# A change to a kernel

A Trainium2 kernel in raw Bass. Each change is traced through the code before it is run; then its result is given, and at the end why.

## The inputs

The reference program's inputs, by name, type and shape:

~~~text
L0_attn_x: float32 [8, 512, 512]
L0_attn_W_DQ: float32 [128, 512]
L0_attn_W_UQ: float32 [2048, 128]
L0_attn_W_QR: float32 [1024, 128]
L0_attn_W_DKV: float32 [128, 512]
L0_attn_W_UK: float32 [2048, 128]
L0_attn_W_UV: float32 [2048, 128]
L0_attn_W_KR: float32 [64, 512]
L0_attn_W_O: float32 [512, 2048]
L0_ffn_gate_w: float32 [8, 512]
L0_ffn_W: float32 [512, 512]
L0_ffn_atoms: float32 [64, 4096]
L0_ffn_expert_atom_weights: float32 [8, 64]
L0_ffn_importance: float32 [8, 4096]
L0_ffn_mask_idx: int32 [4096]
L0_c: float32 [8, 512]
L0_wmod: float32 [512, 3072]
~~~

## The kernel

This version passes the check below. Parts that the changes do not touch are left out, as marked.

~~~python
from contextlib import ExitStack
import concourse.bass as bass
from concourse import mybir
F32 = mybir.dt.float32
F32R = mybir.dt.float32r
I32 = mybir.dt.int32
U32 = mybir.dt.uint32
ALU = mybir.AluOpType
ACT = mybir.ActivationFunctionType
AX = mybir.AxisListType
B, S, D = 8, 512, 512
H, DH, DR, L = 16, 128, 64, 128
P = 128
NT = S // P
KT = D // P
E, NS, NA = 8, 4096, 64
ST = NS // P
NPAIR = H // 2
# ... lines 19 to 22 left out
SCAT_B = ST // B
GROUPS = [[(0, 0)], [(1, 0), (3, S - P)], [(2, 0)]]
GCOLS = [S, S, S - 2 * P]
GOFF = [0, S, 2 * S]
PCOLS = sum(GCOLS)
PE_ORDER = [(0, 0, 0), (1, 1, 0), (1, 3, S - P), (2, 2, 0)]
STEPS = 4
NEWTON = 3 + 3 * STEPS
def linker(eng, semaphore, base, apart=None):
    count = [0]
# ... lines 33 to 39 stand in the diff
def build(nc, x, wd, wuq, wuk, wuv, wqr, wo, gate, w, atoms, eaw, imp, idx_col, idx_row, c, wmod, consts, out):
    ctx = ExitStack()
    with ctx:
        def sb(name, shape, dt=F32):
            return ctx.enter_context(nc.sbuf_tensor(name, shape, dt))
        def sem(name):
            return ctx.enter_context(nc.semaphore(name))
        head_w = nc.dram_tensor("head_w", [H, P, 4, P], F32, kind="Internal").ap()
        gates_d = nc.dram_tensor("gates_d", [B, 2 * D], F32, kind="Internal").ap()
        x1_d = nc.dram_tensor("x1_d", [B * S, D], F32, kind="Internal").ap()
# ... lines 50 to 57 left out
        ow = take(2 * H * D).rearrange("p (s h n) -> p s h n", s=2, h=H)
# ... lines 59 to 67 left out
        h1r = arena[:, 2 * H * D:2 * H * D + 2 * KT * S].rearrange("p (s k n) -> p s k n", s=2, k=KT)
# ... lines 69 to 74 left out
        ident, ones, later = con[:, 4, 0:P], con[:, 4, P:2 * P], con[:, 4, 2 * P:3 * P]
        iota8, trash = con[:, 4, 3 * P:3 * P + 8], con[:, 4, 3 * P + 8:3 * P + 9]
        work = sb("work", [P, 3 * NT * D])
        xb, xn, acc = (work[:, n * NT * D:(n + 1) * NT * D].rearrange("p (t n) -> p t n", t=NT) for n in range(3))
        rows = work[:, NT * D:3 * NT * D].bitcast(I32)
        rawf = work[:, NT * D:2 * NT * D].rearrange("p (u n) -> p u n", u=2)
        mrow, mrow2 = work[0:B, 2 * NT * D:2 * NT * D + 2 * D], work[0:B, 2 * NT * D + 2 * D:3 * NT * D]
# ... lines 82 to 95 left out
        modT = sb("modT", [P, 4, KT, B])
        modb = sb("modb", [P, 4, KT])
        gate_sb = sb("gate_sb", [P, KT, E])
        cT = sb("cT", [P, 4, KT, B])
        atoms_sb = wdr_f = None
        went = sb("went", [P, ST, E])
        went2 = sb("went2", [P, ST, E])
        wcur = sb("wcur", [P, SCAT_B, E])
# ... lines 104 to 106 left out
        sidx = sb("sidx", [P, 4, ST], I32)
        sidf = sb("sidf", [P, 5, ST])
        dest = sb("dest", [P, ST], U32)
        dcur = sb("dcur", [P, SCAT_B], U32)
        eq = attn32[:, :].rearrange("p (u a n) -> p u a n", u=2, a=2)
# ... lines 112 to 118 left out
        sig = clipped[:, 0:3 * ST * E].rearrange("p (a t e) -> p a t e", a=3, e=E)
        ps = ctx.enter_context(nc.psum_tensor("ps", [P, 8, S], F32))
        SC = [ps[:, 0, :], ps[:, 1, :], ps[:, 2, :]]
        QP, RP, VP, LP, OP = ps[:, 3, :], ps[:, 4, :], ps[:, 5, :], ps[:, 6, :], ps[:, 7, :]
        names = """con_in c_in wd_in wd_hi wd_lo g_in silu_e silu mod_in modT_mm modT_ev row_mm row_ev gates_out
            raw_in setA setB set_hi set_lo set_out
            eaw_in at_in at_mm imp_in imp_e sm_e sm sm_tr smT_ev ent idx_in rows_in eq eq_mm dest zero_set zero_out scat cur later x1g
            x_in ga_in modb norm tr h1_ev h1_hi h1_lo cq_mm ck_mm kr_mm cq_hi cq_lo ck_hi ck32 ck_lo ckt_mm ckt_hi ckt_lo kr_t kr_hi kr_lo
            q_mm qr_mm q_hi q_lo qr_t qr_hi qr_lo s_mm s_clip e32 e_hi e_lo pv_mm l_mm rec v_norm a_hi a_lo o_mm o_add acc0 x1 x1_out
# ... lines 128 to 133 stand in the diff
        block = ctx.enter_context(nc.Block())
        x_t = x.rearrange("(b t p) d -> b p t d", t=NT, p=P)
        x1_t = x1_d.rearrange("(b t p) d -> b p t d", t=NT, p=P)
        x1_tile = x1_d.rearrange("(n p) d -> n p d", p=P)
        out_tile = out.rearrange("(n p) d -> n p d", p=P)
        wmod_t = wmod.rearrange("(k p) (g n) -> g p k n", p=P, g=6)
        wuq_t, wuk_t, wuv_t = (a.rearrange("(h d) l -> h d l", d=DH) for a in (wuq, wuk, wuv))
        wo_t = wo.rearrange("(h d) n -> h d n", d=DH)
        table_k = table_d[0:D * D, :].rearrange("(k p r) e -> k p (r e)", k=KT, p=P)
        xt = [xb[:, u, :] for u in range(2)]
        xnt = [xb[:, 2 + u, :] for u in range(2)]
        yt = [xn[:, u, :] for u in range(2)]
        accE = [xn[:, 2 + u, :] for u in range(2)]
        tab = work[:, NT * D:3 * NT * D]
        wrow = clipped[:, 0:D]
        ewf = big[:, :].rearrange("p (u n) -> p u n", u=4)[:, 0:2, :]
# ... lines 150 to 155 stand in the diff
            sp.dma_start(sig[:, 0, :, :].rearrange("p t e -> p (t e)"), imp).then_inc(s["imp_in"], 16)
            sp.dma_start(atoms_sb, atoms[:, 0:NS // 2]).then_inc(s["at_in"], 16)
# ... lines 158 to 189 stand in the diff
            sp.wait_ge(s["gates_out"], 16)
# ... lines 191 to 200 stand in the diff
                    for j in range(2):
# ... lines 202 to 253 stand in the diff
                    h = b * H + p * 2
                    low_rope(h, 0)
                    low_attn(h - 2, 0)
                    low_rope(h + 1, 1)
# ... lines 258 to 269 stand in the diff
            act.wait_ge(s["c_in"], 16)
            act.activation(cT[:, 1, :, :], cT[:, 0, :, :], ACT.Exp, scale=-1.0).then_inc(s["silu_e"], 1)
# ... lines 272 to 317 stand in the diff
                high_query(h + 1, 1)
                exps(h, 0)
                high_query(h + 2, 0)
                exps(h + 1, 1)
                high_attn(h, 0)
                with act.Fori(1, NPAIR - 1) as p:
                    h = b * H + p * 2
# ... lines 325 to 329 left out
                    high_attn(h, 0)
                h = b * H + (H - 2)
                high_query(h + 1, 1)
                exps(h, 0)
                high_attn(h - 1, 1)
                exps(h + 1, 1)
                high_attn(h, 0)
# ... lines 337 to 356 stand in the diff
            def split3(o, wgt, act_, first=True, last=True):
                pe.matmul(o, wgt(0), act_(0), start=first, stop=False)
# ... lines 359 to 379 stand in the diff
                    for k in range(KT):
                        mm = pe.matmul((QP, RP)[g // 3][0:B, :], cT[:, 3, k, :], xb[:, k, :], start=(k == 0), stop=(k == KT - 1))
                else:
                    n = g if g < 2 else g - 1
                    for m in range(KT):
                        for k in range(KT):
# ... lines 386 to 414 stand in the diff
                    keys = slice(i * P, (i + 1) * P)
                    split3(o, lambda k: ckT[:, k, keys], lambda k: qs[:, parity, k, i * P:S], last=False)
# ... lines 417 to 426 stand in the diff
                for n, (g, i, c0) in enumerate(PE_ORDER):
                    cols = slice(GOFF[g] + c0, GOFF[g] + c0 + S - i * P)
                    for k in range(2):
                        mm = pe.matmul(LP[:, i * P:S], onesr, prob[:, parity, k, cols], start=(n == 0 and k == 0), stop=(n == 3 and k == 1))
# ... lines 431 to 444 stand in the diff
                        mm = pe.transpose(bank[:, t * P:(t + 1) * P], xn[:, t, k * P:(k + 1) * P], ident)
                    mm.then_inc(s["tr"], 1)
                banks = [QP, RP, VP, LP]
# ... lines 448 to 474 stand in the diff
                    pair = b * NPAIR + p
                    queries(h + 1, 1, pair)
                    for g in range(3):
                        scores(h, 0, g)
                    values(h - 1, 1)
                    queries(h + 2, 0, pair + 1)
                    for g in range(3):
                        scores(h + 1, 1, g)
                        project(pair - 1, p - 1, g)
                    project(pair - 1, p - 1, 3)
                    values(h, 0)
                h = b * H + (H - 2)
                pair = b * NPAIR + (NPAIR - 1)
                queries(h + 1, 1, pair)
                for g in range(3):
                    scores(h, 0, g)
                values(h - 1, 1)
                for g in range(3):
                    scores(h + 1, 1, g)
                    project(pair - 1, NPAIR - 2, g)
                project(pair - 1, NPAIR - 2, 3)
                values(h, 0)
# ... lines 497 to 524 stand in the diff
                            mm.then_inc(s["e_mm"], 1)
        @block.vector
        def _(dve):
            V = nc.vector
            link = linker(dve, s["ch0"], 0)
            dve.wait_ge(s["con_in"], 16)
            V.tensor_copy(onesr, ones).then_inc(s["ones_r"], 1)
# ... lines 532 to 546 stand in the diff
            link(V.tensor_scalar(sidx[:, 2, :], sidx[:, 0, :], COL_BITS, None, ALU.logical_shift_right))
            link(V.tensor_tensor(sidx[:, 3, :], sidx[:, 1, :], sidx[:, 2, :], ALU.bitwise_or))
            link(V.tensor_copy(sidf[:, 0, :], sidx[:, 3, :]))
# ... lines 550 to 565 stand in the diff
            link(V.tensor_scalar(sidf[:, 3, :], sidf[:, 2, :], 0.0, None, ALU.is_gt))
            link(V.tensor_scalar(sidf[:, 2, :], sidf[:, 0, :], trash, None, ALU.subtract))
# ... lines 568 to 580 stand in the diff
            for n, bank in enumerate((QP, RP)):
                row, aux = mrow[:, n * D:(n + 1) * D], mrow2[:, n * D:(n + 1) * D]
                link(V.tensor_scalar(row, bank[0:B, :], 0.0, 2.0, ALU.is_ge, ALU.mult))
                link(V.tensor_scalar(row, row, 1.0, None, ALU.subtract))
# ... lines 585 to 595 stand in the diff
                bits = nr.bitcast(I32)
                link(V.tensor_scalar(v, mv[:, t0:t0 + n, 1], EPS, None, ALU.add))
                link(V.tensor_scalar(bits[:, 2, t0:t0 + n], bits[:, 0, t0:t0 + n], 1, None, ALU.logical_shift_right))
                link(V.tensor_scalar(bits[:, 1, t0:t0 + n], bits[:, 2, t0:t0 + n], -1.0, float(0x5F3759DF), ALU.mult, ALU.add))
                for step in range(STEPS):
                    link(V.scalar_tensor_tensor(out=a, in0=y, scalar=-0.5, in1=y, op0=ALU.mult, op1=ALU.mult))
                    link(V.tensor_tensor(a, a, v, ALU.mult))
# ... lines 603 to 617 stand in the diff
                                                 in1=bound[:, 0:n], op0=ALU.max, op1=ALU.min)
# ... lines 619 to 634 stand in the diff
            with dve.Fori(0, B) as b:
                link = linker(dve, s["ch1"], b * K1, apart)
                V.tensor_copy(modb[:, :, :], modT[:, :, :, b]).then_inc(s["modb"], 1)
                dve.wait_ge(s["x_in"], b * 16 + 16)
                for t in range(NT):
                    link(V.bn_stats(st6[:, t, :], xb[:, t, :]))
                    link(V.bn_aggr(mv[:, t, :], st6[:, t, :]))
                inverse_root(link, 0, NT)
# ... lines 643 to 661 stand in the diff
                low_query(h, 0)
                rotate(h + 1)
                low_query(h + 1, 1)
                for g in range(3):
                    clip(h, g)
                for g in range(3):
                    low_prob(h, 0, g)
                rotate(h + 2)
                low_query(h + 2, 0)
                for g in range(3):
                    clip(h + 1, g)
# ... lines 673 to 679 stand in the diff
                    pair = b * NPAIR + p
                    rotate(h + 1)
                    low_query(h + 1, 1)
                    for g in range(3):
                        clip(h, g)
                    for g in range(3):
# ... lines 686 to 689 left out
                    for g in range(3):
                        clip(h + 1, g)
                        add_out(pair - 1, g)
                    for g in range(3):
                        low_prob(h + 1, 1, g)
                    add_out(pair - 1, 3)
                    normalise(h)
                h = b * H + (H - 2)
                pair = b * NPAIR + (NPAIR - 1)
# ... lines 699 to 705 left out
                for g in range(3):
                    clip(h + 1, g)
                    add_out(pair - 1, g)
                for g in range(3):
                    low_prob(h + 1, 1, g)
                add_out(pair - 1, 3)
                normalise(h)
                normalise(h + 1)
# ... lines 714 to 732 stand in the diff
                V.tensor_copy(modb[:, :, :], modT[:, :, :, b]).then_inc(s["modb2"], 1)
                dve.wait_ge(s["gb_in"], b * 16 + 16)
                apart(dve)
                with dve.Fori(0, NT // 2) as m:
                    for u in range(2):
                        t = b * NT + m * 2 + u
                        link = linker(dve, s["ch2"], t * K2, apart)
                        dve.wait_ge(s["xt_in"], (b * NT + m * 2) * 16 + 32)
                        link(V.bn_stats(st6[:, u, :], xt[u]))
# ... lines 742 to 773 stand in the diff
    import numpy as np
    import concourse.bacc as bacc
    from concourse.bass_utils import run_bass_kernel_spmd as run
    def g(name):
        return np.asarray(inputs[name])
    def rope_rows(a):
# ... lines 780 to 798 left out
    wqr = g("L0_attn_W_QR").reshape(H, DR, L)
    wqr = np.concatenate([wqr, rope_rows(wqr)], axis=1).transpose(0, 2, 1)
    idx = g("L0_ffn_mask_idx")
    arrays = {
        "x": g("L0_attn_x").reshape(B * S, D), "wd": wd, "wuq": g("L0_attn_W_UQ"), "wuk": g("L0_attn_W_UK"), "wuv": g("L0_attn_W_UV"),
        "wqr": wqr, "wo": g("L0_attn_W_O").T, "gate": g("L0_ffn_gate_w").T, "w": g("L0_ffn_W").T, "atoms": g("L0_ffn_atoms"),
        "eaw": g("L0_ffn_expert_atom_weights"),
        "imp": g("L0_ffn_importance").reshape(E, ST, P).transpose(2, 1, 0).reshape(P, ST * E),
        "idx_col": idx.reshape(ST, P).T, "idx_row": idx, "c": g("L0_c").T, "wmod": g("L0_wmod"), "consts": consts,
# ... lines 808 to 811 left out
    args.append(nc.dram_tensor("out_0", (B * S, D), F32, kind="ExternalOutput").ap())
    build(nc, *args)
    r = run(nc, [arrays], core_ids=[0])
    return r.results[0]["out_0"].reshape(B, S, D)
~~~

## The check

Each version is built for the chip and then run in the instruction-level simulator with its race detector on. The run must end, and the outputs must be finite and agree with the reference within bounds. A version can fail by a data race, a semaphore race, a deadlock, NaN or inf, wrong values, a read of memory that it has not written, or a refusal by the build. The simulator fills memory that was never written with NaN and refuses most reads of bytes that still belong to an earlier tile.

## Change 1, to the kernel above

~~~diff
--- before.py
+++ after.py
@@ -33,7 +33,7 @@
     def link(ins):
         count[0] += 1
         ins.then_inc(semaphore, 1)
-        eng.wait_ge(semaphore, base + count[0])
+        eng.wait_ge(semaphore, base + (count[0] + 1))
         if apart:
             apart(eng)
     return link
@@ -128,6 +128,9 @@
             ch0 ch1 ch2 tab_in w_in ew_f ew_hi ew_lo gb_in modb2 xt_in xnorm2 tr2 h_ev h_hi h_lo lg_mm lg_d lg_e gates
             passed e_mm e_acc y y_out ones_r""".split()
         s = {n: sem(n) for n in names}
+        counters = [n for n in names if not n.endswith(("_in", "_out")) and n not in ("scat", "passed")]
+        def need(eng, name, n):
+            eng.wait_ge(s[name], n + 1)
         def apart(eng):
             eng.sem_inc(s["passed"], 1)
         w_slot = [sem("head_w_in0"), sem("head_w_in1")]
@@ -150,6 +153,8 @@
         @block.sync
         def _(sp):
             sp.dma_start(con[:, :, :], consts).then_inc(s["con_in"], 16)
+            for name in counters:
+                sp.sem_inc(s[name], 1)
             sp.dma_start(smx[:, 0, :], eaw).then_inc(s["eaw_in"], 16)
             sp.dma_start(sidx[:, 0, :], idx_col).then_inc(s["idx_in"], 16)
             sp.dma_start(rows, idx_row.partition_broadcast(P)).then_inc(s["rows_in"], 16)
@@ -158,32 +163,32 @@
             sp.dma_start(cT[:, 0, :, :], c.rearrange("(k p) b -> p k b", p=P)).then_inc(s["c_in"], 16)
             sp.dma_start(wdraw, wd.rearrange("(k p) g n -> p k g n", p=P)).then_inc(s["wd_in"], 16)
             sp.dma_start(gate_sb[:, :, :], gate.rearrange("(k p) e -> p k e", p=P)).then_inc(s["g_in"], 16)
-            sp.wait_ge(s["zero_set"], 1)
+            need(sp, "zero_set", 1)
             for k in range(KT):
                 sp.dma_start(table_k[k].rearrange("p (r n) -> p r n", n=S),
                              recip.rearrange("p (r n) -> p r n", r=1).broadcast_to([P, E, S])).then_inc(s["zero_out"], 16)
             sp.dma_start(table_d[D * D:D * D + P, :], recip[:, 0:E]).then_inc(s["zero_out"], 16)
-            sp.wait_ge(s["at_mm"], 1)
+            need(sp, "at_mm", 1)
             sp.dma_start(atoms_sb, atoms[:, NS // 2:NS]).then_inc(s["at_in"], 16)
-            sp.wait_ge(s["at_mm"], 2)
+            need(sp, "at_mm", 2)
             for g in range(6):
                 if g:
-                    sp.wait_ge(s["modT_mm"], g)
+                    need(sp, "modT_mm", g)
                 sp.dma_start(xb, wmod_t[g]).then_inc(s["mod_in"], 16)
-            sp.wait_ge(s["row_ev"], 2)
+            need(sp, "row_ev", 2)
             sp.dma_start(gates_d, mrow).then_inc(s["gates_out"], 16)
-            sp.wait_ge(s["dest"], 1)
+            need(sp, "dest", 1)
             def head_raw(h, u, stored):
                 for n, src in enumerate((wuq_t, wuk_t, wuv_t)):
                     sp.dma_start(rawf[:, u, n * L:(n + 1) * L], src[h]).then_inc(s["raw_in"], 16)
                 sp.dma_start(rawf[:, u, 3 * L:3 * L + D], wo_t[h]).then_inc(s["raw_in"], 16)
                 sp.dma_start(rawf[:, u, 3 * L + D:4 * L + D], wqr[h]).then_inc(s["raw_in"], 16)
             with sp.Fori(0, H) as h:
-                sp.wait_ge(s["set_hi"], h * 3)
-                sp.wait_ge(s["set_lo"], h * 3)
+                need(sp, "set_hi", h * 3)
+                need(sp, "set_lo", h * 3)
                 head_raw(h, 0, None)
-                sp.wait_ge(s["set_hi"], h * 3 + 3)
-                sp.wait_ge(s["set_lo"], h * 3 + 3)
+                need(sp, "set_hi", h * 3 + 3)
+                need(sp, "set_lo", h * 3 + 3)
                 sp.dma_start(head_w[h], wstage.bitcast(F32)).then_inc(s["set_out"], 16)
                 sp.wait_ge(s["set_out"], h * 16 + 16)
                 apart(sp)
@@ -191,10 +196,10 @@
             for slot in range(2):
                 sp.dma_start(hw[:, slot].bitcast(F32), head_w[slot]).then_inc(w_slot[slot], 16)
             def next_weights(used, head, slot):
-                sp.wait_ge(s["qr_mm"], used)
+                need(sp, "qr_mm", used)
                 sp.dma_start(hw[:, slot].bitcast(F32), head_w[head]).then_inc(w_slot[slot], 16)
             with sp.Fori(0, B) as b:
-                sp.wait_ge(s["x1"], b)
+                need(sp, "x1", b)
                 sp.dma_start(xb, x_t[b]).then_inc(s["x_in"], 16)
                 sp.dma_start(grow[:, :], gates_d[b, 0:D].partition_broadcast(P)).then_inc(s["ga_in"], 16)
                 with sp.Fori(0, NPAIR - 1) as p:
@@ -202,52 +207,51 @@
                         next_weights(b * H + p * 2 + (j + 1), p * 2 + (j + 2), j)
                 for j in range(2):
                     next_weights(b * H + (H - 1 + j), j, j)
-                sp.wait_ge(s["x1"], b + 1)
+                need(sp, "x1", b + 1)
                 sp.dma_start(x1_t[b], acc).then_inc(s["x1_out"], 16)
             sp.wait_ge(s["x1_out"], B * 16)
             for slot in range(2):
                 sp.wait_ge(w_slot[slot], 16 * (B * NPAIR + 1))
             sp.wait_ge(s["scat"], 16 * ST)
             with sp.Fori(0, KT) as k:
-                sp.wait_ge(s["ew_lo"], k * E)
+                need(sp, "ew_lo", k * E)
                 sp.dma_start(tab, table_k[k]).then_inc(s["tab_in"], 16)
                 sp.dma_start(wrow, w.rearrange("(k p) n -> k p n", p=P)[k]).then_inc(s["w_in"], 16)
-            sp.wait_ge(s["ew_lo"], KT * E)
+            need(sp, "ew_lo", KT * E)
             with sp.Fori(0, B) as b:
-                sp.wait_ge(s["y"], b * NT)
+                need(sp, "y", b * NT)
                 sp.dma_start(grow[:, :], gates_d[b, D:2 * D].partition_broadcast(P)).then_inc(s["gb_in"], 16)
                 with sp.Fori(0, NT // 2) as m:
-                    sp.wait_ge(s["y"], b * NT + m * 2)
+                    need(sp, "y", b * NT + m * 2)
                     for u in range(2):
                         sp.dma_start(xt[u], x1_tile[b * NT + m * 2 + u]).then_inc(s["xt_in"], 16)
                     for u in range(2):
-                        sp.wait_ge(s["y"], b * NT + m * 2 + (u + 1))
+                        need(sp, "y", b * NT + m * 2 + (u + 1))
                         sp.dma_start(out_tile[b * NT + m * 2 + u], yt[u]).then_inc(s["y_out"], 16)
+                    sp.wait_ge(s["y_out"], (b * NT + m * 2 + 2) * 16)
             sp.wait_ge(s["y_out"], 16 * B * NT)
         @block.gpsimd
         def _(pool):
             pool.memset(recip[:, :], 0.0).then_inc(s["zero_set"], 1)
             pool.wait_ge(s["zero_out"], 16 * (KT + 1))
-            pool.wait_ge(s["dest"], 1)
+            need(pool, "dest", 1)
             pool.wait_ge(s["gates_out"], 16)
             def low_rope(head, parity):
-                pool.wait_ge(s["qr_hi"], head + 1)
+                need(pool, "qr_hi", head + 1)
                 pool.tensor_tensor(qs[:, parity, 3, :], qrot, qs[:, parity, 2, :].bitcast(F32), ALU.subtract).then_inc(s["qr_lo"], 1)
             def low_attn(head, j):
-                pool.wait_ge(s["a_hi"], head + 1)
+                need(pool, "a_hi", head + 1)
                 pool.tensor_tensor(attn[:, j, 1, :], attn32[:, :], attn[:, j, 0, :].bitcast(F32), ALU.subtract).then_inc(s["a_lo"], 1)
+            pool.memset(acc, 0.0).then_inc(s["acc0"], 1)
             with pool.Fori(0, B) as b:
-                pool.wait_ge(s["x1_out"], b * 16)
-                apart(pool)
-                pool.memset(acc, 0.0).then_inc(s["acc0"], 1)
                 pool.tensor_copy(dcur[:, :], dest[:, bass.ds(b * SCAT_B, SCAT_B)]).then_inc(s["cur"], 1)
                 pool.tensor_copy(wcur[:, :, :], went2[:, bass.ds(b * SCAT_B, SCAT_B), :]).then_inc(s["cur"], 1)
-                pool.wait_ge(s["cur"], b * 2 + 2)
+                need(pool, "cur", b * 2 + 2)
                 for n in range(SCAT_B):
-                    pool.wait_ge(s["scat"], (b * SCAT_B + n) * 16)
-                    apart(pool)
                     pool.indirect_dma_start(table_d, bass.IndirectOffsetOnAxis(ap=dcur[:, n:n + 1], axis=0), wcur[:, n, :], None,
                                             compute_op=ALU.add).then_inc(s["scat"], 16)
+                    pool.wait_ge(s["scat"], (b * SCAT_B + (n + 1)) * 16)
+                    apart(pool)
                 low_rope(b * H, 0)
                 low_rope(b * H + 1, 1)
                 with pool.Fori(1, NPAIR) as p:
@@ -258,12 +262,14 @@
                     low_attn(h - 1, 1)
                 low_attn(b * H + (H - 2), 0)
                 low_attn(b * H + (H - 1), 1)
-                pool.wait_ge(s["scat"], (b * SCAT_B + SCAT_B) * 16)
+                pool.wait_ge(s["x1_out"], b * 16 + 16)
+                apart(pool)
+                pool.memset(acc, 0.0).then_inc(s["acc0"], 1)
         @block.scalar
         def _(act):
             def copy(dst, src, done):
                 act.activation(dst, src, ACT.Copy).then_inc(s[done], 1)
-            act.wait_ge(s["sm"], 1)
+            need(act, "sm", 1)
             act.activation(smx[:, 1, :], smx[:, 0, :], ACT.Exp, bias=sms[:, 0:1], accum_out=sms[:, 1:2]).then_inc(s["sm_e"], 1)
             act.wait_ge(s["imp_in"], 16)
             act.activation(sig[:, 1, :, :], sig[:, 0, :, :], ACT.Exp, scale=-1.0).then_inc(s["imp_e"], 1)
@@ -272,46 +278,45 @@
             act.wait_ge(s["wd_in"], 16)
             copy(wdr[:, 0], wdraw, "wd_hi")
             with act.Fori(0, H) as h:
-                act.wait_ge(s["set_out"], h * 16)
                 act.wait_ge(s["raw_in"], h * 80 + 80)
                 copy(wstage[:, 2, :], rawf[:, 0, 3 * L + D:4 * L + D], "set_hi")
-                act.wait_ge(s["setA"], h + 1)
+                need(act, "setA", h + 1)
                 copy(wstage[:, 0, :], QP[:, 0:P], "set_hi")
-                act.wait_ge(s["setB"], h + 1)
+                need(act, "setB", h + 1)
                 act.activation(ow[:, 0, h, :], RP, ACT.Copy).then_inc(s["set_hi"], 1)
             def high_query(head, parity):
-                act.wait_ge(s["q_mm"], head + 1)
+                need(act, "q_mm", head + 1)
                 copy(qs[:, parity, 0, :], QP, "q_hi")
-                act.wait_ge(s["qr_t"], head + 1)
+                need(act, "qr_t", head + 1)
                 copy(qs[:, parity, 2, :], qrot, "qr_hi")
             def exps(head, parity):
                 for g in range(3):
                     cols = slice(GOFF[g], GOFF[g] + GCOLS[g])
-                    act.wait_ge(s["s_clip"], head * 3 + (g + 1))
+                    need(act, "s_clip", head * 3 + (g + 1))
                     act.activation(expo[:, cols], clipped[:, cols], ACT.Exp, scale=SCALE).then_inc(s["e32"], 1)
                     act.activation(prob[:, parity, 0, cols], clipped[:, cols], ACT.Exp, scale=SCALE).then_inc(s["e_hi"], 1)
             def high_attn(head, j):
-                act.wait_ge(s["v_norm"], head + 1)
+                need(act, "v_norm", head + 1)
                 copy(attn[:, j, 0, :], attn32[:, :], "a_hi")
             with act.Fori(0, B) as b:
                 for k in range(KT):
-                    act.wait_ge(s["tr"], b * KT + (k + 1))
+                    need(act, "tr", b * KT + (k + 1))
                     if k == 0:
-                        act.wait_ge(s["modb"], b + 1)
-                        act.wait_ge(s["h1_lo"], b * KT)
+                        need(act, "modb", b + 1)
+                        need(act, "h1_lo", b * KT)
                     act.activation(h1[:, k, :], [SC[0], SC[1], SC[2], OP][k], ACT.Identity,
                                    bias=modb[:, 0, k:k + 1], scale=modb[:, 1, k:k + 1]).then_inc(s["h1_ev"], 1)
-                    act.wait_ge(s["h1_ev"], b * KT + (k + 1))
+                    need(act, "h1_ev", b * KT + (k + 1))
                     copy(h1r[:, 0, k, :], h1[:, k, :], "h1_hi")
-                act.wait_ge(s["cq_mm"], b + 1)
+                need(act, "cq_mm", b + 1)
                 copy(cq[:, 0, :], QP, "cq_hi")
-                act.wait_ge(s["ck_mm"], b + 1)
+                need(act, "ck_mm", b + 1)
                 copy(ckT[:, 0, :], RP, "ck_hi")
-                act.wait_ge(s["ck_hi"], b + 1)
+                need(act, "ck_hi", b + 1)
                 copy(ckv32, RP, "ck32")
-                act.wait_ge(s["ckt_mm"], b + 1)
+                need(act, "ckt_mm", b + 1)
                 act.activation(ck[:, 0, :, :], LP.rearrange("p (t n) -> p t n", t=NT), ACT.Copy).then_inc(s["ckt_hi"], 1)
-                act.wait_ge(s["kr_t"], b + 1)
+                need(act, "kr_t", b + 1)
                 copy(kr[:, 0, :], krot1, "kr_hi")
                 h = b * H
                 high_query(h, 0)
@@ -337,20 +342,20 @@
                 high_attn(h + 1, 1)
             with act.Fori(0, KT) as k:
                 for e in range(E):
-                    act.wait_ge(s["ew_f"], k * E + (e + 1))
+                    need(act, "ew_f", k * E + (e + 1))
                     act.activation(ew[:, 0, k, e, :], ewf[:, e % 2, :], ACT.Copy).then_inc(s["ew_hi"], 1)
             with act.Fori(0, B) as b:
-                act.wait_ge(s["modb2"], b + 1)
+                need(act, "modb2", b + 1)
                 with act.Fori(0, NT // 2) as m:
                     for u in range(2):
                         t = b * NT + m * 2 + u
-                        act.wait_ge(s["tr2"], t + 1)
+                        need(act, "tr2", t + 1)
                         for k in range(KT):
                             act.activation(hT[:, u, k, :], ps[:, 6, k * P:(k + 1) * P], ACT.Identity,
                                            bias=modb[:, 2, k:k + 1], scale=modb[:, 3, k:k + 1]).then_inc(s["h_ev"], 1)
-                        act.wait_ge(s["h_ev"], t * KT + KT)
+                        need(act, "h_ev", t * KT + KT)
                         act.activation(hTr[:, u, 0, :, :], hT[:, u, :, :], ACT.Copy).then_inc(s["h_hi"], 1)
-                        act.wait_ge(s["lg_d"], t + 1)
+                        need(act, "lg_d", t + 1)
                         act.activation(gw[:, u, 1:2], gw[:, u, 0:1], ACT.Exp).then_inc(s["lg_e"], 1)
         @block.tensor
         def _(pe):
@@ -359,21 +364,21 @@
                 pe.matmul(o, wgt(1), act_(0), start=False, stop=False)
                 return pe.matmul(o, wgt(0), act_(1), start=False, stop=last)
             pe.wait_ge(s["con_in"], 16)
-            pe.wait_ge(s["sm"], 2)
+            need(pe, "sm", 2)
             pe.transpose(VP[0:NA, 0:E], smx[:, 2, :], ident[0:E, 0:E]).then_inc(s["sm_tr"], 1)
-            pe.wait_ge(s["smT_ev"], 1)
+            need(pe, "smT_ev", 1)
             for half in range(2):
                 pe.wait_ge(s["at_in"], 16 * (half + 1))
                 for n in range(ST // 2):
                     t = half * (ST // 2) + n
                     mm = pe.matmul(SC[0][:, t * E:(t + 1) * E], atoms_sb[:, n * P:(n + 1) * P], smT[:, :], start=True, stop=True)
                 mm.then_inc(s["at_mm"], 1)
-            pe.wait_ge(s["ent"], 1)
+            need(pe, "ent", 1)
             with pe.Fori(0, ST // 2) as m:
                 for u in range(2):
-                    pe.wait_ge(s["eq"], m * 2 + (u + 1))
+                    need(pe, "eq", m * 2 + (u + 1))
                     pe.matmul(SC[1 + u][:, bass.ds(m * E, E)], eq[:, u, 0, :], went[:, m * 2 + u, :], start=True, stop=True).then_inc(s["eq_mm"], 1)
-            pe.wait_ge(s["silu"], 1)
+            need(pe, "silu", 1)
             for g in range(6):
                 pe.wait_ge(s["mod_in"], 16 * (g + 1))
                 if g in (2, 5):
@@ -386,29 +391,29 @@
                             mm = pe.matmul(VP[:, (n * KT + m) * B:(n * KT + m + 1) * B], xb[:, k, m * P:(m + 1) * P], cT[:, 3, k, :],
                                            start=(k == 0), stop=(k == KT - 1))
                 mm.then_inc(s["modT_mm"], 1)
-            pe.wait_ge(s["row_ev"], 2)
+            need(pe, "row_ev", 2)
             with pe.Fori(0, H) as h:
                 pe.wait_ge(s["raw_in"], h * 80 + 80)
-                pe.wait_ge(s["set_hi"], h * 3)
-                pe.wait_ge(s["set_lo"], h * 3)
+                need(pe, "set_hi", h * 3)
+                need(pe, "set_lo", h * 3)
                 pe.matmul(QP[:, 0:P], rawf[:, 0, 0:L], rawf[:, 0, L:2 * L], start=True, stop=True).then_inc(s["setA"], 1)
                 pe.matmul(RP, rawf[:, 0, 2 * L:3 * L], rawf[:, 0, 3 * L:3 * L + D], start=True, stop=True).then_inc(s["setB"], 1)
-            pe.wait_ge(s["set_hi"], 3 * H)
-            pe.wait_ge(s["set_lo"], 3 * H)
-            pe.wait_ge(s["wd_lo"], 1)
-            pe.wait_ge(s["ones_r"], 1)
+            need(pe, "set_hi", 3 * H)
+            need(pe, "set_lo", 3 * H)
+            need(pe, "wd_lo", 1)
+            need(pe, "ones_r", 1)
             def queries(head, parity, nw):
                 pe.wait_ge(w_slot[parity], nw * 16 + 16)
-                pe.wait_ge(s["q_hi"], head)
-                pe.wait_ge(s["q_lo"], head)
+                need(pe, "q_hi", head)
+                need(pe, "q_lo", head)
                 split3(QP, lambda i: hw[:, parity, i, :], lambda i: cq[:, i, :]).then_inc(s["q_mm"], 1)
-                pe.wait_ge(s["qr_t"], head)
+                need(pe, "qr_t", head)
                 split3(RP, lambda i: hw[:, parity, 2 + i, :], lambda i: cq[:, i, :]).then_inc(s["qr_mm"], 1)
             def scores(head, parity, g):
                 if g == 0:
-                    pe.wait_ge(s["q_lo"], head + 1)
-                    pe.wait_ge(s["qr_lo"], head + 1)
-                pe.wait_ge(s["s_clip"], head * 3)
+                    need(pe, "q_lo", head + 1)
+                    need(pe, "qr_lo", head + 1)
+                need(pe, "s_clip", head * 3)
                 for i, c0 in GROUPS[g]:
                     n = S - i * P
                     o = SC[g][:, c0:c0 + n]
@@ -417,10 +422,10 @@
                     mm = split3(o, lambda k: kr[:, k, keys], lambda k: qs[:, parity, 2 + k, i * P:S], first=False)
                 mm.then_inc(s["s_mm"], 1)
             def values(head, parity):
-                pe.wait_ge(s["v_norm"], head)
+                need(pe, "v_norm", head)
                 for n, (g, i, c0) in enumerate(PE_ORDER):
                     if n != 2:
-                        pe.wait_ge(s["e_lo"], head * 3 + (g + 1))
+                        need(pe, "e_lo", head * 3 + (g + 1))
                     cols = slice(GOFF[g] + c0, GOFF[g] + c0 + S - i * P)
                     mm = split3(VP[:, i * P:S], lambda k: ck[:, k, i, :], lambda k: prob[:, parity, k, cols], first=(n == 0), last=(n == 3))
                 mm.then_inc(s["pv_mm"], 1)
@@ -431,14 +436,14 @@
                 mm.then_inc(s["l_mm"], 1)
             def project(pair, p, t):
                 if t == 0:
-                    pe.wait_ge(s["a_lo"], pair * 2 + 2)
-                pe.wait_ge(s["o_add"], pair * NT + t)
+                    need(pe, "a_lo", pair * 2 + 2)
+                need(pe, "o_add", pair * NT + t)
                 for j in range(2):
                     mm = split3(OP, lambda k: attn[:, j, k, t * P:(t + 1) * P], lambda k: ow[:, k, p * 2 + j, :], first=(j == 0), last=(j == 1))
                 mm.then_inc(s["o_mm"], 1)
             with pe.Fori(0, B) as b:
-                pe.wait_ge(s["norm"], b * NT + NT)
-                pe.wait_ge(s["o_add"], b * (NPAIR * NT))
+                need(pe, "norm", b * NT + NT)
+                need(pe, "o_add", b * (NPAIR * NT))
                 for k in range(KT):
                     bank = [SC[0], SC[1], SC[2], OP][k]
                     for t in range(NT):
@@ -448,27 +453,27 @@
                 for g, done in enumerate(("cq_mm", "ck_mm", "kr_mm", "kr_mm")):
                     for k in range(KT):
                         if g == 0:
-                            pe.wait_ge(s["h1_lo"], b * KT + (k + 1))
+                            need(pe, "h1_lo", b * KT + (k + 1))
                         mm = split3(banks[g], lambda i: wdr[:, i, k, g, :], lambda i: h1r[:, i, k, :], first=(k == 0), last=(k == KT - 1))
                     mm.then_inc(s[done], 1)
-                pe.wait_ge(s["ck32"], b + 1)
-                pe.wait_ge(s["kr_t"], b + 1)
+                need(pe, "ck32", b + 1)
+                need(pe, "kr_t", b + 1)
                 for t in range(NT):
                     mm = pe.transpose(LP[:, t * P:(t + 1) * P], ckv32[:, t * P:(t + 1) * P], ident)
                 mm.then_inc(s["ckt_mm"], 1)
-                pe.wait_ge(s["cq_lo"], b + 1)
-                pe.wait_ge(s["ck_lo"], b + 1)
+                need(pe, "cq_lo", b + 1)
+                need(pe, "ck_lo", b + 1)
                 nw = b * NPAIR
                 h = b * H
                 queries(h, 0, nw)
                 queries(h + 1, 1, nw)
-                pe.wait_ge(s["kr_lo"], b + 1)
+                need(pe, "kr_lo", b + 1)
                 for g in range(3):
                     scores(h, 0, g)
                 queries(h + 2, 0, nw + 1)
                 for g in range(3):
                     scores(h + 1, 1, g)
-                pe.wait_ge(s["ckt_lo"], b + 1)
+                need(pe, "ckt_lo", b + 1)
                 values(h, 0)
                 with pe.Fori(1, NPAIR - 1) as p:
                     h = b * H + p * 2
@@ -497,28 +502,28 @@
                 values(h + 1, 1)
                 for t in range(NT):
                     project(pair, NPAIR - 1, t)
-            pe.wait_ge(s["ew_lo"], KT * E)
-            pe.wait_ge(s["ew_hi"], KT * E)
+            need(pe, "ew_lo", KT * E)
+            need(pe, "ew_hi", KT * E)
             pe.wait_ge(s["g_in"], 16)
             with pe.Fori(0, B) as b:
                 with pe.Fori(0, NT // 2) as m:
                     for u in range(2):
                         t = b * NT + m * 2 + u
-                        pe.wait_ge(s["xnorm2"], t + 1)
-                        pe.wait_ge(s["h_ev"], t * KT)
+                        need(pe, "xnorm2", t + 1)
+                        need(pe, "h_ev", t * KT)
                         for k in range(KT):
                             mm = pe.transpose(ps[:, 6, k * P:(k + 1) * P], xnt[u][:, k * P:(k + 1) * P], ident)
                         mm.then_inc(s["tr2"], 1)
-                        pe.wait_ge(s["h_lo"], t + 1)
-                        pe.wait_ge(s["gates"], t)
+                        need(pe, "h_lo", t + 1)
+                        need(pe, "gates", t)
                         for k in range(KT):
                             mm = pe.matmul(ps[:, 7, 0:E], hT[:, u, k, :], gate_sb[:, k, :], start=(k == 0), stop=(k == KT - 1))
                         mm.then_inc(s["lg_mm"], 1)
                         for e in range(E):
                             if e < 4:
-                                pe.wait_ge(s["e_acc"], t * E)
+                                need(pe, "e_acc", t * E)
                             else:
-                                pe.wait_ge(s["e_acc"], t * E + (e - 3))
+                                need(pe, "e_acc", t * E + (e - 3))
                             for k in range(KT):
                                 mm = split3(ps[:, e % 4, :], lambda i: hTr[:, u, i, k, :], lambda i: ew[:, i, k, e, :],
                                             first=(k == 0), last=(k == KT - 1))
@@ -532,15 +537,15 @@
             dve.wait_ge(s["eaw_in"], 16)
             link(V.tensor_reduce(sms[:, 2:3], smx[:, 0, :], AX.X, ALU.max))
             V.tensor_scalar(sms[:, 0:1], sms[:, 2:3], -1.0, None, ALU.mult).then_inc(s["sm"], 1)
-            dve.wait_ge(s["sm_e"], 1)
+            need(dve, "sm_e", 1)
             link(V.reciprocal(sms[:, 3:4], sms[:, 1:2]))
             V.tensor_scalar(smx[:, 2, :], smx[:, 1, :], sms[:, 3:4], None, ALU.mult).then_inc(s["sm"], 1)
-            dve.wait_ge(s["sm_tr"], 1)
+            need(dve, "sm_tr", 1)
             V.tensor_copy(smT[:, :], VP[0:NA, 0:E]).then_inc(s["smT_ev"], 1)
-            dve.wait_ge(s["imp_e"], 1)
+            need(dve, "imp_e", 1)
             link(V.tensor_scalar(sig[:, 2, :, :], sig[:, 1, :, :], 1.0, None, ALU.add))
             link(V.reciprocal(sig[:, 1, :, :], sig[:, 2, :, :]))
-            dve.wait_ge(s["at_mm"], 2)
+            need(dve, "at_mm", 2)
             V.tensor_tensor(went[:, :, :].rearrange("p t e -> p (t e)"), SC[0][:, 0:ST * E], sig[:, 1, :, :].rearrange("p t e -> p (t e)"), ALU.mult).then_inc(s["ent"], 1)
             dve.wait_ge(s["idx_in"], 16)
             link(V.tensor_scalar(sidx[:, 1, :], sidx[:, 0, :], D - 1, COL_BITS, ALU.bitwise_and, ALU.logical_shift_left))
@@ -550,16 +555,16 @@
             link(V.tensor_copy(sidf[:, 1, :], sidx[:, 0, :]))
             dve.wait_ge(s["rows_in"], 16)
             with dve.Fori(0, ST // 2) as m:
-                dve.wait_ge(s["eq_mm"], m * 2)
-                dve.wait_ge(s["later"], m * 2)
+                need(dve, "eq_mm", m * 2)
+                need(dve, "later", m * 2)
                 for u in range(2):
                     here = rows[:, bass.ds((m * 2 + u) * P, P)]
                     col = sidf[:, 1, bass.ds(m * 2 + u, 1)]
                     V.tensor_scalar(eq[:, u, 0, :], here, col, None, ALU.is_equal).then_inc(s["eq"], 1)
                     V.scalar_tensor_tensor(out=eq[:, u, 1, :], in0=here, scalar=col, in1=later, op0=ALU.is_equal, op1=ALU.mult,
                                            accum_out=sidf[:, 2, bass.ds(m * 2 + u, 1)]).then_inc(s["later"], 1)
-            dve.wait_ge(s["later"], ST)
-            dve.wait_ge(s["eq_mm"], ST)
+            need(dve, "later", ST)
+            need(dve, "eq_mm", ST)
             w2 = went2[:, :, :].rearrange("p (m u) e -> p u m e", u=2)
             for u in range(2):
                 link(V.tensor_copy(w2[:, u], SC[1 + u][:, 0:ST // 2 * E].rearrange("p (m e) -> p m e", e=E)))
@@ -568,13 +573,13 @@
             link(V.tensor_tensor(sidf[:, 4, :], sidf[:, 2, :], sidf[:, 3, :], ALU.mult))
             link(V.tensor_tensor(sidf[:, 3, :], sidf[:, 0, :], sidf[:, 4, :], ALU.subtract))
             V.tensor_copy(dest[:, :], sidf[:, 3, :]).then_inc(s["dest"], 1)
-            dve.wait_ge(s["silu_e"], 1)
+            need(dve, "silu_e", 1)
             link(V.tensor_scalar(cT[:, 2, :, :], cT[:, 1, :, :], 1.0, None, ALU.add))
             link(V.reciprocal(cT[:, 1, :, :], cT[:, 2, :, :]))
             V.tensor_tensor(cT[:, 3, :, :], cT[:, 0, :, :], cT[:, 1, :, :], ALU.mult).then_inc(s["silu"], 1)
-            dve.wait_ge(s["wd_hi"], 1)
+            need(dve, "wd_hi", 1)
             V.tensor_tensor(wdr[:, 1].rearrange("p k g n -> p (k g n)"), big[:, :], wdr[:, 0].bitcast(F32).rearrange("p k g n -> p (k g n)"), ALU.subtract).then_inc(s["wd_lo"], 1)
-            dve.wait_ge(s["modT_mm"], 6)
+            need(dve, "modT_mm", 6)
             mt = VP[:, 0:4 * KT * B].rearrange("p (g k b) -> p g k b", g=4, k=KT)
             for n in range(4):
                 link(V.tensor_scalar(modT[:, n], mt[:, n], 1.0 if n % 2 else 0.0, None, ALU.add))
@@ -585,11 +590,11 @@
                 link(V.tensor_tensor(aux, bank[0:B, :], row, ALU.mult))
                 V.scalar_tensor_tensor(out=row, in0=aux, scalar=0.25, in1=row, op0=ALU.max, op1=ALU.mult).then_inc(s["row_ev"], 1)
             with dve.Fori(0, H) as h:
-                dve.wait_ge(s["set_hi"], h * 3 + 1)
+                need(dve, "set_hi", h * 3 + 1)
                 V.tensor_tensor(wstage[:, 3, :], rawf[:, 0, 3 * L + D:4 * L + D], wstage[:, 2, :].bitcast(F32), ALU.subtract).then_inc(s["set_lo"], 1)
-                dve.wait_ge(s["set_hi"], h * 3 + 2)
+                need(dve, "set_hi", h * 3 + 2)
                 V.tensor_tensor(wstage[:, 1, :], QP[:, 0:P], wstage[:, 0, :].bitcast(F32), ALU.subtract).then_inc(s["set_lo"], 1)
-                dve.wait_ge(s["set_hi"], h * 3 + 3)
+                need(dve, "set_hi", h * 3 + 3)
                 V.tensor_tensor(ow[:, 1, h, :], RP, ow[:, 0, h, :].bitcast(F32), ALU.subtract).then_inc(s["set_lo"], 1)
             def inverse_root(link, t0, n):
                 v, y, a = (nr[:, k, t0:t0 + n] for k in range(3))
@@ -603,15 +608,15 @@
                     link(V.scalar_tensor_tensor(out=y if step < STEPS - 1 else rstd[:, t0:t0 + n], in0=a, scalar=1.5, in1=y,
                                                 op0=ALU.add, op1=ALU.mult))
             def rotate(head):
-                dve.wait_ge(s["qr_mm"], head + 1)
-                dve.wait_ge(s["qr_lo"], head)
+                need(dve, "qr_mm", head + 1)
+                need(dve, "qr_lo", head)
                 V.tensor_tensor(qrot, RP, cosin, ALU.mult).then_inc(s["qr_t"], 1)
             def low_query(head, parity):
-                dve.wait_ge(s["q_hi"], head + 1)
+                need(dve, "q_hi", head + 1)
                 V.tensor_tensor(qs[:, parity, 1, :], QP, qs[:, parity, 0, :].bitcast(F32), ALU.subtract).then_inc(s["q_lo"], 1)
             def clip(head, g):
-                dve.wait_ge(s["s_mm"], head * 3 + (g + 1))
-                dve.wait_ge(s["e_hi"], head * 3)
+                need(dve, "s_mm", head * 3 + (g + 1))
+                need(dve, "e_hi", head * 3)
                 for i, c0 in GROUPS[g]:
                     n = S - i * P
                     ins = V.scalar_tensor_tensor(out=clipped[:, GOFF[g] + c0:GOFF[g] + c0 + n], in0=SC[g][:, c0:c0 + n], scalar=-CLIP,
@@ -619,16 +624,16 @@
                 ins.then_inc(s["s_clip"], 1)
             def low_prob(head, parity, g):
                 cols = slice(GOFF[g], GOFF[g] + GCOLS[g])
-                dve.wait_ge(s["e_hi"], head * 3 + (g + 1))
+                need(dve, "e_hi", head * 3 + (g + 1))
                 V.tensor_tensor(prob[:, parity, 1, cols], expo[:, cols], prob[:, parity, 0, cols].bitcast(F32), ALU.subtract).then_inc(s["e_lo"], 1)
             def normalise(head):
-                dve.wait_ge(s["l_mm"], head + 1)
+                need(dve, "l_mm", head + 1)
                 V.reciprocal(recip[:, :], LP).then_inc(s["rec"], 1)
-                dve.wait_ge(s["rec"], head + 1)
-                dve.wait_ge(s["a_lo"], head)
+                need(dve, "rec", head + 1)
+                need(dve, "a_lo", head)
                 V.tensor_tensor(attn32[:, :], VP, recip[:, :], ALU.mult).then_inc(s["v_norm"], 1)
             def add_out(pair, t):
-                dve.wait_ge(s["o_mm"], pair * NT + (t + 1))
+                need(dve, "o_mm", pair * NT + (t + 1))
                 V.tensor_tensor(acc[:, t, :], acc[:, t, :], OP, ALU.add).then_inc(s["o_add"], 1)
             dve.wait_ge(s["zero_out"], 16 * (KT + 1))
             K1 = 2 * NT + NEWTON + 2
@@ -643,19 +648,19 @@
                 for t in range(NT):
                     V.tensor_scalar(xn[:, t, :], xb[:, t, :], mv[:, t, 0:1], rstd[:, t:t + 1], ALU.subtract, ALU.mult).then_inc(s["norm"], 1)
                 for k in range(KT):
-                    dve.wait_ge(s["h1_hi"], b * KT + (k + 1))
+                    need(dve, "h1_hi", b * KT + (k + 1))
                     V.tensor_tensor(h1r[:, 1, k, :], h1[:, k, :], h1r[:, 0, k, :].bitcast(F32), ALU.subtract).then_inc(s["h1_lo"], 1)
-                dve.wait_ge(s["cq_hi"], b + 1)
+                need(dve, "cq_hi", b + 1)
                 V.tensor_tensor(cq[:, 1, :], QP, cq[:, 0, :].bitcast(F32), ALU.subtract).then_inc(s["cq_lo"], 1)
-                dve.wait_ge(s["ck32"], b + 1)
+                need(dve, "ck32", b + 1)
                 V.tensor_tensor(ckT[:, 1, :], RP, ckT[:, 0, :].bitcast(F32), ALU.subtract).then_inc(s["ck_lo"], 1)
-                dve.wait_ge(s["kr_mm"], b * 2 + 2)
+                need(dve, "kr_mm", b * 2 + 2)
                 link(V.tensor_tensor(krot2, VP, coscos, ALU.mult))
                 link(V.tensor_tensor(krot1, LP, sinsin, ALU.mult))
                 V.tensor_tensor(krot1, krot1, krot2, ALU.add).then_inc(s["kr_t"], 1)
-                dve.wait_ge(s["kr_hi"], b + 1)
+                need(dve, "kr_hi", b + 1)
                 V.tensor_tensor(kr[:, 1, :], krot1, kr[:, 0, :].bitcast(F32), ALU.subtract).then_inc(s["kr_lo"], 1)
-                dve.wait_ge(s["ckt_hi"], b + 1)
+                need(dve, "ckt_hi", b + 1)
                 V.tensor_tensor(ck[:, 1].rearrange("p t n -> p (t n)"), LP, ck[:, 0].bitcast(F32).rearrange("p t n -> p (t n)"), ALU.subtract).then_inc(s["ckt_lo"], 1)
                 h = b * H
                 rotate(h)
@@ -673,7 +678,7 @@
                 for g in range(3):
                     low_prob(h + 1, 1, g)
                 normalise(h)
-                dve.wait_ge(s["acc0"], b + 1)
+                need(dve, "acc0", b + 1)
                 apart(dve)
                 with dve.Fori(1, NPAIR - 1) as p:
                     h = b * H + p * 2
@@ -714,19 +719,19 @@
                 dve.wait_ge(s["ga_in"], b * 16 + 16)
                 for t in range(NT):
                     add_out(pair, t)
-                dve.wait_ge(s["o_add"], (pair + 1) * NT)
+                need(dve, "o_add", (pair + 1) * NT)
                 for t in range(NT):
                     V.tensor_tensor(acc[:, t, :], acc[:, t, :], grow[:, :], ALU.mult).then_inc(s["x1g"], 1)
-                dve.wait_ge(s["x1g"], b * NT + NT)
+                need(dve, "x1g", b * NT + NT)
                 ins = V.tensor_tensor(acc[:, :, :], acc[:, :, :], xb[:, :, :], ALU.add).then_inc(s["x1"], 1)
             with dve.Fori(0, KT) as k:
                 dve.wait_ge(s["tab_in"], k * 16 + 16)
                 dve.wait_ge(s["w_in"], k * 16 + 16)
                 for e in range(E):
                     if e < 2:
-                        dve.wait_ge(s["ew_lo"], k * E)
+                        need(dve, "ew_lo", k * E)
                     V.tensor_tensor(ewf[:, e % 2, :], tab.rearrange("p (n e) -> p e n", e=E)[:, e, :], wrow, ALU.add).then_inc(s["ew_f"], 1)
-                    dve.wait_ge(s["ew_hi"], k * E + (e + 1))
+                    need(dve, "ew_hi", k * E + (e + 1))
                     V.tensor_tensor(ew[:, 1, k, e, :], ewf[:, e % 2, :], ew[:, 0, k, e, :].bitcast(F32), ALU.subtract).then_inc(s["ew_lo"], 1)
             K2 = 12 + NEWTON
             with dve.Fori(0, B) as b:
@@ -742,32 +747,31 @@
                         link(V.bn_aggr(mv[:, u, :], st6[:, u, :]))
                         inverse_root(link, u, 1)
                         V.tensor_scalar(xnt[u], xt[u], mv[:, u, 0:1], rstd[:, u:u + 1], ALU.subtract, ALU.mult).then_inc(s["xnorm2"], 1)
-                        dve.wait_ge(s["h_hi"], t + 1)
+                        need(dve, "h_hi", t + 1)
                         V.tensor_tensor(hTr[:, u, 1], hT[:, u], hTr[:, u, 0].bitcast(F32), ALU.subtract).then_inc(s["h_lo"], 1)
-                        dve.wait_ge(s["lg_mm"], t + 1)
+                        need(dve, "lg_mm", t + 1)
                         link(V.tensor_scalar(lg[:, u, :], ps[:, 7, 0:E], 50.0, -50.0, ALU.min, ALU.max))
                         link(V.max(top[:, u, :], lg[:, u, :]))
                         V.tensor_scalar(gw[:, u, 0:1], top[:, u, 1:2], top[:, u, 0:1], None, ALU.subtract).then_inc(s["lg_d"], 1)
                         link(V.max_index(topi[:, u, :], top[:, u, :], lg[:, u, :]))
                         link(V.tensor_copy(topf[:, u, :], topi[:, u, :]))
-                        dve.wait_ge(s["lg_e"], t + 1)
+                        need(dve, "lg_e", t + 1)
                         link(V.tensor_scalar(gw[:, u, 2:3], gw[:, u, 1:2], 1.0, None, ALU.add))
                         link(V.reciprocal(gw[:, u, 3:4], gw[:, u, 2:3]))
                         link(V.tensor_tensor(gw[:, u, 4:5], gw[:, u, 1:2], gw[:, u, 3:4], ALU.mult))
                         link(V.tensor_scalar(gt[:, u, 0, :], iota8, topf[:, u, 0:1], gw[:, u, 3:4], ALU.is_equal, ALU.mult))
                         link(V.tensor_scalar(gt[:, u, 1, :], iota8, topf[:, u, 1:2], gw[:, u, 4:5], ALU.is_equal, ALU.mult))
                         V.tensor_tensor(gt[:, u, 2, :], gt[:, u, 0, :], gt[:, u, 1, :], ALU.add).then_inc(s["gates"], 1)
-                        dve.wait_ge(s["gates"], t + 1)
+                        need(dve, "gates", t + 1)
                         for e in range(E):
-                            dve.wait_ge(s["e_mm"], t * E + (e + 1))
+                            need(dve, "e_mm", t * E + (e + 1))
                             if e == 0:
                                 V.tensor_scalar(accE[u], ps[:, 0, :], gt[:, u, 2, 0:1], None, ALU.mult).then_inc(s["e_acc"], 1)
                             else:
-                                dve.wait_ge(s["e_acc"], t * E + e)
+                                need(dve, "e_acc", t * E + e)
                                 V.scalar_tensor_tensor(out=accE[u], in0=ps[:, e % 4, :], scalar=gt[:, u, 2, e:e + 1], in1=accE[u],
                                                        op0=ALU.mult, op1=ALU.add).then_inc(s["e_acc"], 1)
-                        dve.wait_ge(s["e_acc"], t * E + E)
-                        dve.wait_ge(s["y_out"], (b * NT + m * 2) * 16)
+                        need(dve, "e_acc", t * E + E)
                         link(V.tensor_tensor(accE[u], accE[u], grow[:, :], ALU.mult))
                         V.tensor_tensor(yt[u], accE[u], xt[u], ALU.add).then_inc(s["y"], 1)
 def kernel(**inputs):
~~~

### Trace

1. Diff, in order.
 - `link` waits `base + (count[0] + 1)`.
 - New: a list `counters` (names not ending in `_in` or `_out`, without `scat` and `passed`) and `need(eng, name, n)`, which waits for `n + 1`.
 - SP adds 1 to every counter by `sp.sem_inc(s[name], 1)`, after issuing the `consts` DMA.
 - SP, Pool, ACT, PE and DVE waits on counters become `need`.
 - SP gains a `y_out` wait at the end of each `m` trip, and DVE loses its `y_out` wait before `yt`.
 - Pool: `memset(acc)` moves to once before the loop plus once at the end of each trip after `x1_out` `b * 16 + 16`. The `scat` wait moves behind each indirect DMA, and the trailing `scat` wait goes.
 - ACT loses `set_out` `h * 16` in the head loop.

2. Does the bias agree everywhere? Waits left as `wait_ge` in the printed code name `con_in`, `eaw_in`, `imp_in`, `at_in`, `mod_in`, `raw_in`, `set_out`, `gates_out`, `zero_out`, `x1_out`, `y_out`, `xt_in`, `x_in`, `ga_in`, `gb_in`, `tab_in`, `w_in`, `idx_in`, `rows_in`, `c_in`, `wd_in`, `g_in`, `scat` and `w_slot`. None is biased: the suffix rule or the exclusion covers the names, and `w_slot` is made outside `names`. `ch0`, `ch1`, `ch2` are biased and `link` adds one. The first `ch0` link waits for 2, made of SP's 1 and the instruction's 1. Thresholds match.

3. Can a biased wait be met by the wrong increments? SP's increments stand before the `eaw` DMA in its program. DVE waits for `eaw_in` before its first link, so that link and later DVE increments follow the bias. ACT starts with `need(act, "sm", 1)`, value 2, whose DVE part comes after `eaw_in`. PE's first counter wait is `sm` at 3. Two producers can precede the bias: DVE's `ones_r` (after `con_in` only) and Pool's `zero_set`. Each gets exactly two increments up to its wait for 2 (`need(pe, "ones_r", 1)`, `need(sp, "zero_set", 1)`), so both are required in either order. A wait with n = 0, such as `need(pe, "set_hi", 0)`, now needs 1, which SP's bias alone supplies before any `set_hi`.

4. ACT's lost `set_out` wait. `wstage` is read by the `head_w[h]` DMA, and ACT writes it again in trip h+1. At h = 1 ACT waits for `raw_in` 160. SP issues those five DMAs only after `sp.wait_ge(s["set_out"], h * 16 + 16)` of trip 0, value 16. The same chain holds at h = 15 with 240. The line in SP's loop carries the order transitively.

5. DVE's lost `y_out` wait. `yt[u]` is `xn[:, u]`, read by the output DMA. For b = 0, m = 1, DVE waits for `xt_in` at 2*16 + 32 = 64. SP issues those two loads after the new wait `(0 + 0 + 2) * 16 = 32`, which is every output DMA so far. At b = 7, m = 1 the wait is 512 = 16 * B * NT, also the final total. Across b the same wait precedes the next `gb_in` load. Covered.

6. Pool scatter. For b = 0, n = 0: DMA, then a wait for 16, then the next. SCAT_B is 32/8 = 4; trip 0 ends at 64 and trip 7 at 512 = 16 * ST. `dcur` and `wcur` are rewritten only after the previous trip's last wait. Accumulating DMAs stay one at a time, as the Trainium skill's DMA page asks for accumulates on the same bytes. Nothing is lost with the trailing wait.

7. `acc0` counts. Before the loop: one memset, biased value 2; DVE in b = 0 does `need(dve, "acc0", 1)`, value 2. The end of trip 0 makes it 3, which b = 1 needs. The end of trip 6 makes 9, needed in b = 7. The end of trip 7 makes 10, which no printed line waits for.

8. Is the first memset safe? `acc` is `work[:, 4096:6144]` (NT * D = 2048). Earlier users are `rows` (2048 to 6144) and `mrow`/`mrow2`. Pool has waited for `dest` and `gates_out` 16, and `dest` follows the last read of `rows`. `rawf` lies in 2048 to 4096. Safe.

9. Are middle memsets safe? At b = 0 Pool waits for `x1_out` 16, so the store from `acc` is done. DVE touches `acc` again only after `acc0` 3. Low parts of trip 0 come before it in Pool's order, so `x1` can still be reached: no cycle.

10. What uses the bytes after the last memset? In trip b = 7 Pool waits for `x1_out` 128 and issues `memset(acc, 0.0)` on `work[:, 4096:6144]`. SP, on its own sequencer, waits for `x1_out` `B * 16` = 128, both `w_slot` values and `scat` 512. Scatter 512 was reached before Pool's last `low_attn`, so it says nothing of the memset. Then in k = 0 `need(sp, "ew_lo", 0)` waits for 1, the bias, and `sp.dma_start(tab, table_k[k])` writes `tab = work[:, NT * D:3 * NT * D]`, columns 2048 to 6144. The two writes share columns 4096 to 6143 in all partitions.

11. Does some line order them? Neither SP, DVE nor ACT waits on `acc0` after b = 7, and Pool has no later instruction that signals. Both are released by the same semaphore value 128. DVE waits only for `tab_in` and `w_in`, which say nothing of Pool. DVE's reads of `tab` for k = 0 are therefore unordered with the memset too. The former placement had no memset after the last `x1_out`, so this pair is new. The Trainium skill's overview says engines run in parallel and synchronize only through semaphores, and that unsynced access to one memory is a hazard.

12. Remaining places. `need(sp, "x1", b)` and the `xb` load keep their order. FFN `xn` and `accE` are outside the memset's columns only from `tab` onward: `xnt` and `yt` do not meet `acc`.

13. Weighing. The bias is consistent, and the removed `set_out` and `y_out` waits are replaced by SP's own waits. The final `memset(acc)` against the first `tab` load is unordered on every schedule, so the race detector should report it whichever lands first. Zeros in the table would be the numerical effect if it landed late. A complaint about the two unordered bias increments is less likely, since both waits need both. Forecast: a data race between Pool's last memset and the SP DMA into `tab`.

Verdict before the run: it fails with a data race (chance of passing: 4 in 100).

### Result

The version failed with a data race.

~~~text
RaceCondition: Single-core race (core 0)
WRITE(work) without proper synchronization with prior op WRITE(work) which is Pool instruction #326, but this WRITE is only synchronized with Pool instructions through #325. The current op is SDMA packets on HWDGE queue of SP (qSPDynamicHW) engines 0,1,2,3,4,5,6,7,8,9,10,11,12,13,14,15 (#272 on engine 0).
Prior Instruction I-473 :  PL Memset out=[dt.float32@work_set+4096:[[6144, 128], [1, 2048]]] mode=Const constant=0  update:S[acc0]++1
Current Instruction I-297 :  SP DMACopy out=[dt.float32@work_set+2048:[[6144, 128], [1, 4096]], R64[SP_bcreg0_lo:SP_bcreg0_hi]] in=[dt.float32@table_d_set:R[SP_tmp_295][[4096, 128], [1, 4096]], R64[SP_bcreg0_lo:SP_bcreg0_hi]] queue=qSPDynamicHW mode=Copy oob_is_err=True cce_op=AluOpType.bypass single_packet=False ant_dge_precooked=True  update:S[tab_in]+=16
~~~

## Trying a fix

Steps 10 and 11 found this: Pool instruction #326, memset I-473 on columns 4096 to 6143, is the prior write, and SP DMA I-297 into `tab`, columns 2048 to 6143, the current one. SP needs all nine `acc0` increments before that load.

~~~diff
--- before.py
+++ after.py
@@ -214,4 +214,5 @@
                 sp.wait_ge(w_slot[slot], 16 * (B * NPAIR + 1))
             sp.wait_ge(s["scat"], 16 * ST)
+            need(sp, "acc0", B + 1)
             with sp.Fori(0, KT) as k:
                 need(sp, "ew_lo", k * E)
~~~

One memset before the loop and eight in it, with SP's bias, make 10, exactly what `need` with B + 1 waits for. Pool's last memset needs only `x1_out` 128, already issued by SP, so no cycle arises. DVE's `tab` reads follow through `tab_in`. The remaining risk is the FFN phase behind this load, where the moved `y_out` wait has not yet been shown clean; recounting it gives a complete order. Chance of passing: 90 in 100.

The patched version passed the check.

The pass confirms that one `acc0` wait clears the reported race and that the check finds no second fault behind it; the patched version was not run on a chip. The patch cures the fault. Besides the first `tab` load, which has to wait, it holds back only the SP DMAs behind it, the first of them into `wrow`, and the change stays whole. No other printed place needs mending.

## Why change 1 failed

The deciding rule comes from the overview of the Trainium skill: engines run in parallel and synchronize only through semaphores, so unsynced access to the same memory is a hazard. Before the change, the last memset came at the start of trip 7. DVE's `acc0` wait led on to `x1`, the store and SP's `x1_out` wait, which put it before the load. A chip would be exposed too: zeros landing late would wipe part of the table (not run).

The trace in hindsight. The trace's forecast was right, and steps 10 and 11 decided it. Step 7 had already counted the unawaited 10, the value that the patched version now awaits.

Two side remarks are false. Step 11 says "DVE waits only for `tab_in` and `w_in`"; the first read also follows `need(dve, "ew_lo", k * E)`, which at k = 0 the bias meets at 1, so the conclusion stands. Step 12 says "outside the memset's columns only from `tab` onward"; `xn`, with `accE` in it, is columns 2048 to 4095 and never meets 4096 to 6143.

The doubt over unordered bias increments is settled for the simulator: the patched version keeps them and passes.

To carry over. When a buffer's clear moves from the start of a loop trip to its end, check the clear issued in the last trip: find who next writes or reads those bytes, under any alias, and the wait that orders it after the clear.
